# A change to a kernel

A Trainium2 kernel in Tile for eight cores. Each change is traced through the code before it is run; then its result is given, and at the end why.

## The inputs

From the reference program:

~~~python
kernel_name = 'mk_xattn_ffn_d1_seqx_r4_959b85'
~~~

The reference program's inputs, by name, type and shape, before any split over the cores:

~~~text
x: bfloat16 [4, 512, 256]
ctx_512: bfloat16 [4, 1024, 128]
L0_xattn_Wk: bfloat16 [256, 256]
L0_xattn_bk: bfloat16 [256]
L0_xattn_Wq: bfloat16 [256, 256]
L0_xattn_bq: bfloat16 [256]
L0_xattn_Wv: bfloat16 [256, 256]
L0_xattn_bv: bfloat16 [256]
L0_xattn_Wck: bfloat16 [128, 256]
L0_xattn_bck: bfloat16 [256]
L0_xattn_Wcq: bfloat16 [256, 256]
L0_xattn_bcq: bfloat16 [256]
L0_xattn_Wcv: bfloat16 [128, 256]
L0_xattn_bcv: bfloat16 [256]
L0_xattn_Wp: bfloat16 [256, 256]
L0_xattn_bp: bfloat16 [256]
L0_ffn_router_scale: bfloat16 [256]
L0_ffn_router_w: bfloat16 [256, 8]
L0_ffn_gating_w: bfloat16 [8, 2, 512, 256]
L0_ffn_linear_w: bfloat16 [8, 512, 256]
L0_ffn_per_expert_scale: bfloat16 [8]
~~~

## The kernel

This version passes the check below.

~~~python
from concourse import bass, mybir
from concourse.kernels.custom_comms.mesh import tile_mesh_allgather_device
F32 = mybir.dt.float32
BF = mybir.dt.bfloat16
HF = mybir.dt.float16
U32 = mybir.dt.uint32
AF = mybir.ActivationFunctionType
ALU = mybir.AluOpType
AX = mybir.AxisListType
GROUPS = [list(range(8))]
BIG = 65504.0
SHIFT_SELF = 2.0
SHIFT_CROSS = 6.0
def input_shard_spec():
    return {
        "x": (("core_a", "core_b"), None, None),
        "ctx_512": (("core_a", "core_b"), None, None),
        "L0_ffn_gating_w": (("core_a", "core_b", "hbm"), None, None, None),
    }
def bc(ap, dim, n):
    if not isinstance(ap, bass.AP):
        ap = ap[:]
    ap = ap.unsqueeze(dim)
    sh = list(ap.shape)
    sh[dim] = n
    return ap.broadcast_to(sh)
def kernel(tc, ins, outs):
    nc = tc.nc
    out = outs[0]
    PE, V, S, G = nc.tensor, nc.vector, nc.scalar, nc.gpsimd
    pid = nc.partition_id()
    r = pid % 2
    L = lambda n: ins["L0_xattn_" + n]
    FW = lambda n: ins["L0_ffn_" + n]
    with (
        tc.sbuf_pool(name="c", bufs=1) as c,
        tc.sbuf_pool(name="p", bufs=3) as pp,
        tc.psum_pool(name="ps", bufs=2) as psp,
        tc.psum_pool(name="pa", bufs=2) as pap,
        tc.psum_pool(name="pm", bufs=2) as pmp,
    ):
        def slot(dt=F32):
            return psp.tile([128, 2, 512 if dt == F32 else 1024], dt, name="s" + str(dt)[-2:], tag="s")
        def misc(dt=F32):
            return pmp.tile([128, 512 if dt == F32 else 1024], dt, name="m" + str(dt)[-2:], tag="m")
        x_sb = c.tile([128, 4, 256], BF, name="x_sb")
        xv = ins["x"][0].rearrange("(t p) d -> p t d", p=128)
        ctx_sb = c.tile([128, 8, 128], BF, name="ctx_sb")
        W = {}
        for nm in ("Wk", "Wq", "Wcq", "Wck", "Wv", "Wcv", "Wp"):
            W[nm] = c.tile([128, L(nm).shape[0] // 128, 256], BF, name=nm)
        vecs = c.tile([16, 128], BF, name="vecs")
        def ldw(eng, nm):
            eng.dma_start(out=W[nm][:], in_=L(nm).rearrange("(k p) n -> p k n", p=128))
        def ldv(eng, i, t):
            eng.dma_start(out=vecs[2 * i:2 * i + 2, :], in_=t.rearrange("(k p) -> k p", p=128))
        nc.sync.dma_start(out=x_sb[:, 0:2], in_=xv[:, 0:2])
        nc.scalar.dma_start(out=x_sb[:, 2:4], in_=xv[:, 2:4])
        ldv(G, 0, L("bq"))
        ldv(G, 1, L("bk"))
        ldv(G, 2, L("bcq"))
        ldv(G, 3, L("bck"))
        ldw(nc.sync, "Wq")
        ldw(nc.scalar, "Wk")
        nc.sync.dma_start(out=ctx_sb[:], in_=ins["ctx_512"][0].rearrange("(p t) d -> p t d", p=128))
        ldw(nc.scalar, "Wck")
        ldw(nc.sync, "Wcq")
        ldw(nc.sync, "Wv")
        ldw(nc.sync, "Wcv")
        ldv(nc.sync, 4, FW("router_scale"))
        ldv(nc.sync, 5, L("bv"))
        ldv(nc.sync, 6, L("bcv"))
        gw = c.tile([128, 8, 256], BF, name="gw")
        nc.sync.dma_start(out=gw[:], in_=FW("gating_w")[0].rearrange("g (b p) d -> p (g b) d", p=128))
        ldw(nc.sync, "Wp")
        xo = c.tile([128, 2, 256], BF, name="xo")
        xov = ins["x"][0].rearrange("(c p two) d -> two p c d", two=2, p=128)
        nc.sync.dma_start(out=xo[:], in_=xov[bass.ds(r, 1)].squeeze(0))
        bpb = c.tile([128, 256], BF, name="bpb")
        nc.sync.dma_start(out=bpb[:], in_=bc(L("bp"), 0, 128))
        pes = c.tile([128, 8], BF, name="pes")
        nc.sync.dma_start(out=pes[:], in_=bc(FW("per_expert_scale"), 0, 128))
        rw = c.tile([128, 2, 8], BF, name="rw")
        nc.sync.dma_start(out=rw[:], in_=FW("router_w").rearrange("(k p) e -> p k e", p=128))
        lw = c.tile([128, 8, 4, 256], BF, name="lw")
        for e in range(0, 8, 2):
            nc.sync.dma_start(out=lw[:, e:e + 2], in_=FW("linear_w")[e:e + 2].rearrange("e (b p) d -> p e b d", p=128))
        half = c.tile([128, 4], F32, name="half")
        G.memset(half[:], -0.5)
        idf = c.tile([128, 128], F32, name="idf")
        G.memset(idf[:], 1.0)
        G.affine_select(out=idf[:], in_=idf[:], pattern=[[-1, 128]], compare_op=ALU.is_equal, fill=0.0, base=0,
                        channel_multiplier=1)
        identh = c.tile([128, 128], HF, name="identh")
        G.tensor_copy(out=identh[:], in_=idf[:])
        ident = c.tile([128, 128], BF, name="ident")
        G.tensor_copy(out=ident[:], in_=idf[:])
        hm = c.tile([128, 8], F32, name="hm")
        V.tensor_reduce(out=hm[:], in_=idf[:].rearrange("p (h s) -> p h s", s=16), axis=AX.X, op=ALU.add)
        hmask = c.tile([128, 8], HF, name="hmask")
        V.tensor_copy(out=hmask[:], in_=hm[:])
        tri = c.tile([128, 128], F32, name="tri")
        G.memset(tri[:], BIG)
        G.affine_select(out=tri[:], in_=tri[:], pattern=[[1, 128]], compare_op=ALU.is_ge, fill=0.0, base=0,
                        channel_multiplier=-1)
        msk = c.tile([128, 64], HF, name="msk")
        G.tensor_copy(out=msk[:], in_=tri[:, bass.ds(r, 64, step=2)])
        psA = [c.tile([128, 4, 256], HF, name=f"psA{i}") for i in range(2)]
        psB = [c.tile([128, 2, 512], HF, name=f"psB{i}") for i in range(2)]
        for t in psA + psB:
            G.memset(t[:, :, 0:64], 0.0)
        va = c.tile([128, 4, 16, 17], HF, name="va")
        vca = c.tile([128, 8, 16, 17], HF, name="vca")
        G.memset(va[:, :, :, 16:17], 1.0)
        G.memset(vca[:, :, :, 16:17], 1.0)
        io8 = c.tile([128, 8], F32, name="io8")
        G.iota(io8[:], pattern=[[1, 8]], base=0, channel_multiplier=0, allow_small_or_imprecise_dtypes=True)
        def ln_stats(src_list, nm):
            n = len(src_list)
            st = c.tile([128, n, 6], F32, name=nm + "st")
            mv = c.tile([128, n, 2], F32, name=nm + "mv")
            rs = c.tile([128, n], F32, name=nm + "rs")
            ve = c.tile([128, n], F32, name=nm + "ve")
            for t in range(n):
                V.bn_stats(out=st[:, t], in_=src_list[t])
            for t in range(n):
                V.bn_aggr(out=mv[:, t], in_=st[:, t])
            V.tensor_scalar(out=ve[:], in0=mv[:, :, 1], scalar1=1e-5, scalar2=None, op0=ALU.add)
            G.tensor_tensor(out=rs[:], in0=ve[:], in1=half[:, 0:n], op=ALU.pow)
            return mv, rs
        mv1, rs1 = ln_stats([x_sb[:, t] for t in range(4)], "l1")
        xn = c.tile([128, 4, 256], HF, name="xn")
        xnT = c.tile([128, 2, 512], HF, name="xnT")
        for t in range(4):
            V.tensor_scalar(out=xn[:, t], in0=x_sb[:, t], scalar1=mv1[:, t, 0:1], scalar2=rs1[:, t:t + 1],
                            op0=ALU.subtract, op1=ALU.mult)
        for hf in range(2):
            xps = misc(HF)
            for t in range(2):
                for kc in range(2):
                    PE.transpose(xps[:, kc * 256 + t * 128:kc * 256 + t * 128 + 128],
                                 xn[:, 2 * hf + t, kc * 128:(kc + 1) * 128], identh[:])
            src = xps[:, 0:512].rearrange("p (k t) -> p k t", k=2)
            if hf == 0:
                V.tensor_copy(out=xnT[:, :, 0:256], in_=src)
            else:
                S.copy(out=xnT[:, :, 256:512], in_=src)
        vps = misc(BF)
        PE.transpose(vps[:, 0:8], vecs[0:8, :], ident[0:8, 0:8])
        vec = c.tile([128, 8], F32, name="vec")
        V.tensor_copy(out=vec[:], in_=vps[:, 0:8])
        qT = {"s": c.tile([128, 2, 256], HF, name="qTs"), "c": c.tile([128, 2, 256], HF, name="qTc")}
        qz = {"s": c.tile([128, 2, 8, 256], HF, name="qzs"), "c": c.tile([128, 2, 8, 256], HF, name="qzc")}
        kT = c.tile([128, 2, 512], HF, name="kT")
        kcT = c.tile([128, 2, 1024], HF, name="kcT")
        def proj_q(nm, wn, b0, ct, eng, meng):
            qp = misc()
            for kc in range(2):
                PE.matmul(qp[:, 0:256], lhsT=W[wn][:, kc, ct * 128:(ct + 1) * 128],
                          rhs=xnT[:, kc, bass.ds(r, 256, step=2)], start=kc == 0, stop=kc == 1)
            if eng is V:
                V.tensor_scalar(out=qT[nm][:, ct], in0=qp[:, 0:256], scalar1=vec[:, b0 + ct:b0 + ct + 1],
                                scalar2=None, op0=ALU.add)
            else:
                S.activation(out=qT[nm][:, ct], in_=qp[:, 0:256], func=AF.Identity, bias=vec[:, b0 + ct:b0 + ct + 1])
            for h in range(0, 8, 4):
                meng.tensor_tensor(out=qz[nm][:, ct, h:h + 4], in0=bc(qT[nm][:, ct], 1, 4),
                                   in1=bc(hmask[:, h:h + 4], 2, 256), op=ALU.mult)
        def proj_k(ct, eng):
            kp = misc()
            for kc in range(2):
                PE.matmul(kp[:], lhsT=W["Wk"][:, kc, ct * 128:(ct + 1) * 128], rhs=xnT[:, kc], start=kc == 0,
                          stop=kc == 1)
            if eng is V:
                V.tensor_scalar(out=kT[:, ct], in0=kp[:], scalar1=vec[:, 2 + ct:3 + ct], scalar2=None, op0=ALU.add)
            else:
                S.activation(out=kT[:, ct], in_=kp[:], func=AF.Identity, bias=vec[:, 2 + ct:3 + ct])
        proj_q("s", "Wq", 0, 0, V, V)
        proj_k(0, S)
        proj_q("s", "Wq", 0, 1, V, V)
        proj_k(1, S)
        def proj_v(t0):
            vp = misc()
            for t in range(2):
                for kc in range(2):
                    PE.matmul(vp[:, t * 256:(t + 1) * 256], lhsT=xnT[:, kc, (t0 + t) * 128:(t0 + t + 1) * 128],
                              rhs=W["Wv"][:, kc], start=(kc == 0 and t == 0), stop=kc == 1, skip_group_check=True)
            V.tensor_copy(out=va[:, t0:t0 + 2, :, 0:16], in_=vp[:].rearrange("p (t h d) -> p t h d", t=2, d=16))
        proj_v(0)
        proj_v(2)
        ctxT = c.tile([128, 1024], BF, name="ctxT")
        def bg_front():
            cps = misc(BF)
            for t in range(8):
                PE.transpose(cps[:, t * 128:(t + 1) * 128], ctx_sb[:, t], ident[:])
            V.tensor_copy(out=ctxT[:], in_=cps[:])
            yield
            proj_q("c", "Wcq", 4, 0, V, G)
            yield
            for ct in range(2):
                for hf in range(2):
                    kp = misc()
                    PE.matmul(kp[:], lhsT=W["Wck"][:, 0, ct * 128:(ct + 1) * 128],
                              rhs=ctxT[:, hf * 512:(hf + 1) * 512], start=True, stop=True)
                    V.tensor_scalar(out=kcT[:, ct, hf * 512:(hf + 1) * 512], in0=kp[:],
                                    scalar1=vec[:, 6 + ct:7 + ct], scalar2=None, op0=ALU.add)
                    yield
                if ct == 0:
                    proj_q("c", "Wcq", 4, 1, V, G)
                    yield
            for t in range(0, 8, 2):
                vp = misc()
                for j in range(2):
                    PE.matmul(vp[:, j * 256:(j + 1) * 256], lhsT=ctxT[:, (t + j) * 128:(t + j + 1) * 128],
                              rhs=W["Wcv"][:, 0], start=j == 0, stop=True, skip_group_check=True)
                V.tensor_copy(out=vca[:, t:t + 2, :, 0:16], in_=vp[:].rearrange("p (t h d) -> p t h d", t=2, d=16))
                yield
        gmine = c.tile([128, 2048], BF, name="gmine")
        gT = c.tile([128, 8, 2048], BF, name="gT")
        res = c.tile([128, 2, 256], F32, name="res")
        rws = c.tile([128, 2, 2, 8], BF, name="rws")
        def bg_w():
            for kc in range(2):
                gp = misc(BF)
                for b in range(8):
                    PE.transpose(gp[:, b * 128:b * 128 + 128], gw[:, b, kc * 128:(kc + 1) * 128], ident[:])
                V.tensor_copy(out=gmine[:, kc * 1024:(kc + 1) * 1024], in_=gp[:])
                yield
            tile_mesh_allgather_device(tc, gT[:], gmine[:], "R p f -> S p R f", replica_groups=GROUPS)
            vps = misc(BF)
            PE.transpose(vps[:, 0:16], vecs[0:16, :], ident[0:16, 0:16])
            vecb = c.tile([128, 6], BF, name="vecb")
            V.tensor_copy(out=vecb[:], in_=vps[:, 8:14])
            rwf = c.tile([128, 2, 8], F32, name="rwf")
            V.tensor_tensor(out=rwf[:], in0=rw[:], in1=bc(vecb[:, 0:2], 2, 8), op=ALU.mult)
            V.tensor_copy(out=rws[:, :, 0], in_=rwf[:])
            V.tensor_tensor(out=rws[:, :, 1], in0=rwf[:], in1=rws[:, :, 0], op=ALU.subtract)
            for ch in range(2):
                G.tensor_tensor(out=res[:, ch], in0=xo[:, ch], in1=bpb[:], op=ALU.add)
            yield
            rp = misc()
            for j in range(4):
                PE.matmul(rp[:, 0:256], lhsT=vecb[:, 2 + j:3 + j].broadcast_to([128, 128]), rhs=W["Wp"][:, j % 2],
                          start=j == 0, stop=j == 3)
            for ch in range(2):
                V.tensor_tensor(out=res[:, ch], in0=res[:, ch], in1=rp[:, 0:256], op=ALU.add)
            yield
        def score(dst, nm, kt, h, k0, q0, n):
            ct, hh = h // 8, h % 8
            PE.matmul(dst, lhsT=kt[:, ct, k0 * 128:(k0 + 1) * 128], rhs=qz[nm][:, ct, hh, q0:q0 + n], start=True,
                      stop=True, skip_group_check=True)
        class Acc:
            def __init__(self, vt):
                self.t = pap.tile([128, 16, 17], F32, name="av", tag="av")
                self.vt, self.first = vt, True
            def add(self, h, P, kb):
                PE.matmul(self.t[:, h, :], lhsT=P, rhs=self.vt[:, kb, h, :], start=self.first, stop=True,
                          skip_group_check=True)
                self.first = False
        def self_unit(ch, u, acc):
            per = 4 if ch == 0 else 2
            hs = list(range(u * per, (u + 1) * per))
            sp = slot()
            if ch == 0:
                pt = psA[u % 2]
                for i, h in enumerate(hs):
                    o = (i % 2) * 192
                    score(sp[:, i // 2, o:o + 64], "s", kT, h, 1, 64, 64)
                    score(sp[:, i // 2, o + 64:o + 192], "s", kT, h, 0, 0, 128)
                S.activation(out=pt[:, :, 64:256].rearrange("p (a b) c -> p a b c", a=2),
                             in_=sp[:, :, 0:384].rearrange("p a (b c) -> p a b c", b=2), func=AF.Exp, scale=0.25,
                             bias=-SHIFT_SELF)
                kbs = (1, 0)
            else:
                pt = psB[u % 2]
                for i, h in enumerate(hs):
                    score(sp[:, i, 0:64], "s", kT, h, 3, 192, 64)
                    score(sp[:, i, 64:192], "s", kT, h, 2, 128, 128)
                    score(sp[:, i, 192:320], "s", kT, h, 0, 128, 128)
                    score(sp[:, i, 320:448], "s", kT, h, 1, 128, 128)
                S.activation(out=pt[:, :, 64:512], in_=sp[:, :, 0:448], func=AF.Exp, scale=0.25, bias=-SHIFT_SELF)
                kbs = (3, 2, 0, 1)
            dv = pt[:, :, 64:192].rearrange("p h (a b) -> p h a b", a=2)
            V.tensor_tensor(out=dv, in0=dv, in1=bc(bc(msk[:], 1, 2), 1, len(hs)), op=ALU.min)
            return [(acc, h, pt[:, i, 128 * j:128 * j + 128], kb) for i, h in enumerate(hs)
                    for j, kb in enumerate(kbs)]
        def cross_unit(ch, h, acc):
            sp = slot()
            for kb in range(8):
                score(sp[:, kb // 4, (kb % 4) * 128:(kb % 4) * 128 + 128], "c", kcT, h, kb, ch * 128, 128)
            pt = pp.tile([128, 8, 128], HF, name="pc")
            S.activation(out=pt[:].rearrange("p (a b) c -> p a (b c)", a=2), in_=sp[:], func=AF.Exp, scale=0.25,
                         bias=-SHIFT_CROSS)
            return [(acc, h, pt[:, kb], kb) for kb in range(8)]
        pend = []
        def flush(jobs):
            for a, h, P, kb in pend:
                a.add(h, P, kb)
            pend[:] = jobs
        def normalize(acc, nm):
            rc = c.tile([128, 16], F32, name="rc" + nm)
            y = c.tile([128, 16, 16], F32, name="y" + nm)
            V.reciprocal(out=rc[:], in_=acc.t[:, :, 16])
            V.tensor_tensor(out=y[:], in0=acc.t[:, :, 0:16], in1=bc(rc[:], 2, 16), op=ALU.mult)
            return y
        x2 = c.tile([128, 2, 256], F32, name="x2")
        fT = c.tile([128, 2, 256], HF, name="fT")
        fL = c.tile([128, 2, 256], HF, name="fL")
        xs = c.tile([128, 8, 2, 256], HF, name="xs")
        fin = c.tile([128, 2, 256], BF, name="fin")
        def post(ch, ys, yc):
            n = str(ch)
            Q0 = ch * 128
            y = c.tile([128, 256], F32, name="y" + n)
            V.tensor_tensor(out=y[:], in0=ys[:].rearrange("p a b -> p (a b)"),
                            in1=yc[:].rearrange("p a b -> p (a b)"), op=ALU.add)
            yT = c.tile([128, 2, 256], BF, name="yT" + n)
            yp = misc()
            for kc in range(2):
                PE.transpose(yp[:, kc * 128:(kc + 1) * 128], y[:, kc * 128:(kc + 1) * 128], idf[:])
            V.tensor_copy(out=yT[:, 0], in_=yp[:, 0:256])
            V.tensor_tensor(out=yT[:, 1], in0=yp[:, 0:256], in1=yT[:, 0], op=ALU.subtract)
            yield
            op = misc()
            for j in range(4):
                PE.matmul(op[:, 0:256], lhsT=yT[:, j // 2, (j % 2) * 128:(j % 2) * 128 + 128], rhs=W["Wp"][:, j % 2],
                          start=j == 0, stop=j == 3)
            V.tensor_tensor(out=x2[:, ch], in0=op[:, 0:256], in1=res[:, ch], op=ALU.add)
            mv, rs = ln_stats([x2[:, ch]], "l2" + n)
            xf = c.tile([128, 256], F32, name="xf" + n)
            V.tensor_scalar(out=xf[:], in0=x2[:, ch], scalar1=mv[:, 0, 0:1], scalar2=rs[:, 0:1], op0=ALU.subtract,
                            op1=ALU.mult)
            yield
            fp = misc()
            for kc in range(2):
                PE.transpose(fp[:, kc * 128:kc * 128 + 128], xf[:, kc * 128:(kc + 1) * 128], idf[:])
            fpv = fp[:, 0:256].rearrange("p (a b) -> p a b", a=2)
            V.tensor_copy(out=fT[:, :, Q0:Q0 + 128], in_=fpv)
            V.tensor_tensor(out=fL[:, :, Q0:Q0 + 128], in0=fpv, in1=fT[:, :, Q0:Q0 + 128], op=ALU.subtract)
            yield
            lp = misc()
            for j in range(4):
                PE.matmul(lp[:, 0:16], lhsT=(fT, fL)[j // 2][:, j % 2, Q0:Q0 + 128],
                          rhs=rws[:, j % 2].rearrange("p a b -> p (a b)"), start=j == 0, stop=j == 3)
            lg2 = c.tile([128, 2, 8], F32, name="lg2" + n)
            lg = c.tile([128, 8], F32, name="lg" + n)
            V.tensor_copy(out=lg2[:], in_=lp[:, 0:16].rearrange("p (b e) -> p b e", b=2))
            V.tensor_tensor(out=lg[:], in0=lg2[:, 0], in1=lg2[:, 1], op=ALU.add)
            ms = c.tile([128, 2], F32, name="ms" + n)
            V.tensor_tensor(out=ms[:, 0:1], in0=rs[:], in1=rs[:], op=ALU.mult)
            V.tensor_tensor(out=ms[:, 0:1], in0=ms[:, 0:1], in1=mv[:, :, 1], op=ALU.mult)
            V.tensor_scalar(out=ms[:, 0:1], in0=ms[:, 0:1], scalar1=1e-6, scalar2=None, op0=ALU.add)
            G.tensor_tensor(out=ms[:, 1:2], in0=ms[:, 0:1], in1=half[:, 0:1], op=ALU.pow)
            mx = c.tile([128, 8], F32, name="mx" + n)
            mi = c.tile([128, 8], U32, name="mi" + n)
            mif = c.tile([128, 2], F32, name="mif" + n)
            V.max(out=mx[:], in_=lg[:])
            V.max_index(out=mi[:], in_max=mx[:], in_values=lg[:])
            V.tensor_copy(out=mif[:], in_=mi[:, 0:2])
            dd = c.tile([128, 1], F32, name="dd" + n)
            V.tensor_tensor(out=dd[:], in0=mx[:, 0:1], in1=mx[:, 1:2], op=ALU.subtract)
            V.tensor_tensor(out=dd[:], in0=dd[:], in1=ms[:, 1:2], op=ALU.mult)
            th = c.tile([128, 1], F32, name="th" + n)
            S.activation(out=th[:], in_=dd[:], func=AF.Tanh, scale=1.0 / 32.0)
            c2 = c.tile([128, 2], F32, name="c2" + n)
            V.tensor_scalar(out=c2[:, 0:1], in0=th[:], scalar1=0.5, scalar2=0.5, op0=ALU.mult, op1=ALU.add)
            V.tensor_scalar(out=c2[:, 1:2], in0=th[:], scalar1=-0.5, scalar2=0.5, op0=ALU.mult, op1=ALU.add)
            oh = c.tile([128, 2, 8], F32, name="oh" + n)
            for k in range(2):
                V.tensor_scalar(out=oh[:, k], in0=io8[:], scalar1=mif[:, k:k + 1], scalar2=c2[:, k:k + 1],
                                op0=ALU.is_equal, op1=ALU.mult)
            cwf = c.tile([128, 8], F32, name="cwf" + n)
            cw = c.tile([128, 8], BF, name="cw" + n)
            V.tensor_tensor(out=cwf[:], in0=oh[:, 0], in1=oh[:, 1], op=ALU.add)
            V.tensor_tensor(out=cw[:], in0=cwf[:], in1=pes[:], op=ALU.mult)
            yield
            for e0 in (0, 4):
                cb = misc()
                for e in range(4):
                    PE.matmul(cb[:, e * 128:e * 128 + 128], lhsT=cw[:, e0 + e:e0 + e + 1].broadcast_to([128, 128]),
                              rhs=ident[:], start=True, stop=True, skip_group_check=True)
                V.tensor_tensor(out=xs[:, e0:e0 + 4, :, Q0:Q0 + 128], in0=bc(fT[:, :, Q0:Q0 + 128], 1, 4),
                                in1=bc(cb[:].rearrange("p (e t) -> p e t", e=4), 2, 2), op=ALU.mult)
                yield
        def gate(dst, e, g, hb, ch, first):
            for kc in range(2):
                w0 = kc * 1024 + g * 512 + hb * 128
                PE.matmul(dst, lhsT=gT[:, e, w0:w0 + 128],
                          rhs=(fT[:, kc] if g == 0 else xs[:, e, kc])[:, ch * 128:(ch + 1) * 128],
                          start=(kc == 0 and first), stop=kc == 1, skip_group_check=True)
        GA = c.tile([128, 8, 2, 4, 128], BF, name="GA")
        def gates_bg(ch):
            for e in range(8):
                for g in range(2):
                    gp = misc()
                    for hb in range(4):
                        gate(gp[:, hb * 128:(hb + 1) * 128], e, g, hb, ch, hb == 0)
                    V.tensor_copy(out=GA[:, e, g], in_=gp[:].rearrange("p (a b) -> p a b", a=4))
                    yield
        def down(acc, at, e, last):
            for hb in range(4):
                PE.matmul(acc, lhsT=at[:, hb], rhs=lw[:, e, hb], start=(e == 0 and hb == 0), stop=(last and hb == 3),
                          skip_group_check=True)
        def finish(ch, acc):
            V.tensor_tensor(out=fin[:, ch], in0=acc, in1=x2[:, ch], op=ALU.add)
        def run(*gens):
            for g in gens:
                yield from g
        def step(g, n=1):
            for _ in range(n):
                next(g, None)
        bg = run(bg_front(), bg_w())
        aS = [Acc(va), None]
        for u in range(4):
            flush(self_unit(0, u, aS[0]))
            step(bg, 2)
        aS[1] = Acc(va)
        for u in range(8):
            flush(self_unit(1, u, aS[1]))
            if u == 0:
                ys0 = normalize(aS[0], "s0")
            step(bg, 1)
        for _ in bg:
            pass
        aC = [Acc(vca), None]
        for h in range(16):
            flush(cross_unit(0, h, aC[0]))
            if h == 0:
                ys1 = normalize(aS[1], "s1")
        aC[1] = Acc(vca)
        bg = None
        for h in range(16):
            flush(cross_unit(1, h, aC[1]))
            if h == 0:
                yc0 = normalize(aC[0], "c0")
                bg = run(post(0, ys0, yc0), gates_bg(0))
            else:
                step(bg, 2)
        flush([])
        for _ in bg:
            pass
        yc1 = normalize(aC[1], "c1")
        pB = post(1, ys1, yc1)
        oA = pap.tile([128, 256], F32, name="oA", tag="av")
        at = c.tile([128, 8, 4, 128], BF, name="at")
        gel = c.tile([128, 8, 4, 128], BF, name="gel")
        for e in range(0, 8, 2):
            step(pB, 1)
            S.activation(out=gel[:, e:e + 2], in_=GA[:, e:e + 2, 0], func=AF.Gelu_apprx_tanh)
            V.tensor_tensor(out=at[:, e:e + 2], in0=GA[:, e:e + 2, 1], in1=gel[:, e:e + 2], op=ALU.mult)
            for j in range(2):
                down(oA[:], at[:, e + j], e + j, e + j == 7)
        finish(0, oA[:])
        for _ in pB:
            pass
        oB = pap.tile([128, 256], F32, name="oB", tag="av")
        prev = None
        for e in range(8):
            gp = slot()
            for g in range(2):
                for hb in range(4):
                    gate(gp[:, g, hb * 128:(hb + 1) * 128], e, g, hb, 1, hb == 0)
            ge = pp.tile([128, 512], BF, name="ge")
            S.activation(out=ge[:], in_=gp[:, 0], func=AF.Gelu_apprx_tanh)
            a2 = pp.tile([128, 4, 128], BF, name="a2")
            V.tensor_tensor(out=a2[:].rearrange("p a b -> p (a b)"), in0=gp[:, 1], in1=ge[:], op=ALU.mult)
            if prev is not None:
                down(oB[:], prev, e - 1, False)
            prev = a2
        down(oB[:], prev, 7, True)
        finish(1, oB[:])
        every = c.tile([128, 8, 512], BF, name="every")
        tile_mesh_allgather_device(tc, every[:], fin[:].rearrange("p a b -> p (a b)"), "R p f -> S p R f",
                                   replica_groups=GROUPS)
        ov = out.rearrange("b (c p two) d -> p b two c d", two=2, p=128)
        for b in range(4):
            for two in range(2):
                nc.sync.dma_start(out=ov[:, b, two], in_=every[:, 2 * b + two].rearrange("p (c d) -> p c d", c=2))
~~~

## The check

Each version is built for the chip and then run in the instruction-level simulator with its race detector on. The run must end, and the outputs must be finite and agree with the reference within bounds. A version can fail by a data race, a semaphore race, a deadlock, NaN or inf, wrong values, a read of memory that it has not written, or a refusal by the build. The simulator fills memory that was never written with NaN and refuses most reads of bytes that still belong to an earlier tile. Tile gives a tile its slot at its first write; tiles of one tag take their slots in the order in which the code first writes them, while other ready work may be reordered; a deadlock over slots is found when the kernel is built.

## Change 1, to the kernel above

~~~diff
--- before.py
+++ after.py
@@ -34,10 +34,11 @@
     FW = lambda n: ins["L0_ffn_" + n]
     with (
         tc.sbuf_pool(name="c", bufs=1) as c,
-        tc.sbuf_pool(name="p", bufs=3) as pp,
-        tc.psum_pool(name="ps", bufs=2) as psp,
-        tc.psum_pool(name="pa", bufs=2) as pap,
-        tc.psum_pool(name="pm", bufs=2) as pmp,
+        tc.sbuf_pool(name="p", bufs=4) as pp,
+        tc.psum_pool(name="ps", bufs=3) as psp,
+        tc.psum_pool(name="pa", bufs=1) as pap,
+        tc.psum_pool(name="pm", bufs=1) as pmp,
+        tc.manual_schedule(engines={mybir.EngineType.PE, mybir.EngineType.Activation}),
     ):
         def slot(dt=F32):
             return psp.tile([128, 2, 512 if dt == F32 else 1024], dt, name="s" + str(dt)[-2:], tag="s")
@@ -56,14 +57,14 @@
             eng.dma_start(out=vecs[2 * i:2 * i + 2, :], in_=t.rearrange("(k p) -> k p", p=128))
         nc.sync.dma_start(out=x_sb[:, 0:2], in_=xv[:, 0:2])
         nc.scalar.dma_start(out=x_sb[:, 2:4], in_=xv[:, 2:4])
-        ldv(G, 0, L("bq"))
-        ldv(G, 1, L("bk"))
-        ldv(G, 2, L("bcq"))
-        ldv(G, 3, L("bck"))
+        nc.sync.dma_start(out=ctx_sb[:], in_=ins["ctx_512"][0].rearrange("(p t) d -> p t d", p=128))
+        ldv(nc.scalar, 0, L("bq"))
+        ldv(nc.scalar, 1, L("bk"))
+        ldv(nc.sync, 2, L("bcq"))
+        ldv(nc.sync, 3, L("bck"))
+        ldw(nc.scalar, "Wck")
         ldw(nc.sync, "Wq")
-        ldw(nc.scalar, "Wk")
-        nc.sync.dma_start(out=ctx_sb[:], in_=ins["ctx_512"][0].rearrange("(p t) d -> p t d", p=128))
-        ldw(nc.scalar, "Wck")
+        ldw(nc.sync, "Wk")
         ldw(nc.sync, "Wcq")
         ldw(nc.sync, "Wv")
         ldw(nc.sync, "Wcv")
@@ -91,30 +92,30 @@
         G.memset(idf[:], 1.0)
         G.affine_select(out=idf[:], in_=idf[:], pattern=[[-1, 128]], compare_op=ALU.is_equal, fill=0.0, base=0,
                         channel_multiplier=1)
-        identh = c.tile([128, 128], HF, name="identh")
-        G.tensor_copy(out=identh[:], in_=idf[:])
         ident = c.tile([128, 128], BF, name="ident")
         G.tensor_copy(out=ident[:], in_=idf[:])
-        hm = c.tile([128, 8], F32, name="hm")
-        V.tensor_reduce(out=hm[:], in_=idf[:].rearrange("p (h s) -> p h s", s=16), axis=AX.X, op=ALU.add)
-        hmask = c.tile([128, 8], HF, name="hmask")
-        V.tensor_copy(out=hmask[:], in_=hm[:])
-        tri = c.tile([128, 128], F32, name="tri")
-        G.memset(tri[:], BIG)
-        G.affine_select(out=tri[:], in_=tri[:], pattern=[[1, 128]], compare_op=ALU.is_ge, fill=0.0, base=0,
-                        channel_multiplier=-1)
+        identh = c.tile([128, 128], HF, name="identh")
+        pmask = c.tile([128, 2], F32, name="pmask")
         msk = c.tile([128, 64], HF, name="msk")
-        G.tensor_copy(out=msk[:], in_=tri[:, bass.ds(r, 64, step=2)])
-        psA = [c.tile([128, 4, 256], HF, name=f"psA{i}") for i in range(2)]
-        psB = [c.tile([128, 2, 512], HF, name=f"psB{i}") for i in range(2)]
-        for t in psA + psB:
-            G.memset(t[:, :, 0:64], 0.0)
+        psA = [c.tile([128, 4, 256], HF, name=f"psA{i}") for i in range(4)]
+        psB = [c.tile([128, 2, 512], HF, name=f"psB{i}") for i in range(4)]
         va = c.tile([128, 4, 16, 17], HF, name="va")
         vca = c.tile([128, 8, 16, 17], HF, name="vca")
-        G.memset(va[:, :, :, 16:17], 1.0)
-        G.memset(vca[:, :, :, 16:17], 1.0)
         io8 = c.tile([128, 8], F32, name="io8")
-        G.iota(io8[:], pattern=[[1, 8]], base=0, channel_multiplier=0, allow_small_or_imprecise_dtypes=True)
+        def late_consts():
+            G.tensor_copy(out=identh[:], in_=idf[:])
+            tri = c.tile([128, 128], F32, name="tri")
+            G.memset(tri[:], BIG)
+            G.affine_select(out=tri[:], in_=tri[:], pattern=[[1, 128]], compare_op=ALU.is_ge, fill=0.0, base=0,
+                            channel_multiplier=-1)
+            G.tensor_copy(out=msk[:], in_=tri[:, bass.ds(r, 64, step=2)])
+            G.memset(va[:, :, :, 16:17], 1.0)
+            for t in psA:
+                G.memset(t[:, :, 0:64], 0.0)
+            G.memset(vca[:, :, :, 16:17], 1.0)
+            for t in psB:
+                G.memset(t[:, :, 0:64], 0.0)
+            G.iota(io8[:], pattern=[[1, 8]], base=0, channel_multiplier=0, allow_small_or_imprecise_dtypes=True)
         def ln_stats(src_list, nm):
             n = len(src_list)
             st = c.tile([128, n, 6], F32, name=nm + "st")
@@ -129,56 +130,68 @@
             G.tensor_tensor(out=rs[:], in0=ve[:], in1=half[:, 0:n], op=ALU.pow)
             return mv, rs
         mv1, rs1 = ln_stats([x_sb[:, t] for t in range(4)], "l1")
+        late_consts()
+        for par in range(2):
+            V.tensor_reduce(out=pmask[:, par:par + 1],
+                            in_=idf[:].rearrange("p (j two s) -> p two j s", two=2, s=16)[:, par], axis=AX.XY,
+                            op=ALU.add)
+        vps = misc(BF)
+        PE.transpose(vps[:, 0:8], vecs[0:8, :], ident[0:8, 0:8])
+        vec = c.tile([128, 8], F32, name="vec")
+        V.tensor_copy(out=vec[:], in_=vps[:, 0:8])
+        cps = pap.tile([128, 1024], BF, name="cps", tag="av")
+        for t in range(8):
+            PE.transpose(cps[:, t * 128:(t + 1) * 128], ctx_sb[:, t], ident[:])
+        ctxT = c.tile([128, 1024], BF, name="ctxT")
+        S.copy(out=ctxT[:], in_=cps[:])
+        qz = {"s": c.tile([128, 2, 2, 256], HF, name="qzs"), "c": c.tile([128, 2, 2, 256], HF, name="qzc")}
+        kT = c.tile([128, 2, 512], HF, name="kT")
+        kcT = c.tile([128, 2, 1024], HF, name="kcT")
+        kp0 = slot()
+        for hf in range(2):
+            PE.matmul(kp0[:, hf], lhsT=W["Wck"][:, 0, 0:128], rhs=ctxT[:, hf * 512:(hf + 1) * 512], start=True,
+                      stop=True)
+        S.activation(out=kcT[:, 0].rearrange("p (a b) -> p a b", a=2), in_=kp0[:], func=AF.Identity,
+                     bias=vec[:, 6:7])
         xn = c.tile([128, 4, 256], HF, name="xn")
         xnT = c.tile([128, 2, 512], HF, name="xnT")
         for t in range(4):
             V.tensor_scalar(out=xn[:, t], in0=x_sb[:, t], scalar1=mv1[:, t, 0:1], scalar2=rs1[:, t:t + 1],
                             op0=ALU.subtract, op1=ALU.mult)
+        xps = slot(HF)
         for hf in range(2):
-            xps = misc(HF)
             for t in range(2):
                 for kc in range(2):
-                    PE.transpose(xps[:, kc * 256 + t * 128:kc * 256 + t * 128 + 128],
+                    PE.transpose(xps[:, hf, kc * 256 + t * 128:kc * 256 + t * 128 + 128],
                                  xn[:, 2 * hf + t, kc * 128:(kc + 1) * 128], identh[:])
-            src = xps[:, 0:512].rearrange("p (k t) -> p k t", k=2)
+            src = xps[:, hf, 0:512].rearrange("p (k t) -> p k t", k=2)
             if hf == 0:
                 V.tensor_copy(out=xnT[:, :, 0:256], in_=src)
             else:
                 S.copy(out=xnT[:, :, 256:512], in_=src)
-        vps = misc(BF)
-        PE.transpose(vps[:, 0:8], vecs[0:8, :], ident[0:8, 0:8])
-        vec = c.tile([128, 8], F32, name="vec")
-        V.tensor_copy(out=vec[:], in_=vps[:, 0:8])
-        qT = {"s": c.tile([128, 2, 256], HF, name="qTs"), "c": c.tile([128, 2, 256], HF, name="qTc")}
-        qz = {"s": c.tile([128, 2, 8, 256], HF, name="qzs"), "c": c.tile([128, 2, 8, 256], HF, name="qzc")}
-        kT = c.tile([128, 2, 512], HF, name="kT")
-        kcT = c.tile([128, 2, 1024], HF, name="kcT")
-        def proj_q(nm, wn, b0, ct, eng, meng):
-            qp = misc()
+        def mm_q(dst, wn, ct):
             for kc in range(2):
-                PE.matmul(qp[:, 0:256], lhsT=W[wn][:, kc, ct * 128:(ct + 1) * 128],
-                          rhs=xnT[:, kc, bass.ds(r, 256, step=2)], start=kc == 0, stop=kc == 1)
-            if eng is V:
-                V.tensor_scalar(out=qT[nm][:, ct], in0=qp[:, 0:256], scalar1=vec[:, b0 + ct:b0 + ct + 1],
-                                scalar2=None, op0=ALU.add)
+                PE.matmul(dst, lhsT=W[wn][:, kc, ct * 128:(ct + 1) * 128], rhs=xnT[:, kc, bass.ds(r, 256, step=2)],
+                          start=kc == 0, stop=kc == 1, skip_group_check=True)
+        def ev_q(nm, src, b0, ct):
+            for par in range(2):
+                V.tensor_scalar(out=qz[nm][:, par, ct], in0=src, scalar1=vec[:, b0 + ct:b0 + ct + 1],
+                                scalar2=pmask[:, par:par + 1], op0=ALU.add, op1=ALU.mult)
+        def mm_k(dst, ct):
+            for kc in range(2):
+                PE.matmul(dst, lhsT=W["Wk"][:, kc, ct * 128:(ct + 1) * 128], rhs=xnT[:, kc], start=kc == 0,
+                          stop=kc == 1)
+        qps = slot()
+        kps = slot()
+        for ct in range(2):
+            mm_q(qps[:, ct, 0:256], "Wq", ct)
+            ev_q("s", qps[:, ct, 0:256], 0, ct)
+            mm_k(kps[:, ct], ct)
+            if ct == 0:
+                S.activation(out=kT[:, ct], in_=kps[:, ct], func=AF.Identity, bias=vec[:, 2 + ct:3 + ct])
             else:
-                S.activation(out=qT[nm][:, ct], in_=qp[:, 0:256], func=AF.Identity, bias=vec[:, b0 + ct:b0 + ct + 1])
-            for h in range(0, 8, 4):
-                meng.tensor_tensor(out=qz[nm][:, ct, h:h + 4], in0=bc(qT[nm][:, ct], 1, 4),
-                                   in1=bc(hmask[:, h:h + 4], 2, 256), op=ALU.mult)
-        def proj_k(ct, eng):
-            kp = misc()
-            for kc in range(2):
-                PE.matmul(kp[:], lhsT=W["Wk"][:, kc, ct * 128:(ct + 1) * 128], rhs=xnT[:, kc], start=kc == 0,
-                          stop=kc == 1)
-            if eng is V:
-                V.tensor_scalar(out=kT[:, ct], in0=kp[:], scalar1=vec[:, 2 + ct:3 + ct], scalar2=None, op0=ALU.add)
-            else:
-                S.activation(out=kT[:, ct], in_=kp[:], func=AF.Identity, bias=vec[:, 2 + ct:3 + ct])
-        proj_q("s", "Wq", 0, 0, V, V)
-        proj_k(0, S)
-        proj_q("s", "Wq", 0, 1, V, V)
-        proj_k(1, S)
+                V.tensor_scalar(out=kT[:, ct], in0=kps[:, ct], scalar1=vec[:, 2 + ct:3 + ct], scalar2=None,
+                                op0=ALU.add)
         def proj_v(t0):
             vp = misc()
             for t in range(2):
@@ -186,28 +199,17 @@
                     PE.matmul(vp[:, t * 256:(t + 1) * 256], lhsT=xnT[:, kc, (t0 + t) * 128:(t0 + t + 1) * 128],
                               rhs=W["Wv"][:, kc], start=(kc == 0 and t == 0), stop=kc == 1, skip_group_check=True)
             V.tensor_copy(out=va[:, t0:t0 + 2, :, 0:16], in_=vp[:].rearrange("p (t h d) -> p t h d", t=2, d=16))
-        proj_v(0)
-        proj_v(2)
-        ctxT = c.tile([128, 1024], BF, name="ctxT")
         def bg_front():
-            cps = misc(BF)
-            for t in range(8):
-                PE.transpose(cps[:, t * 128:(t + 1) * 128], ctx_sb[:, t], ident[:])
-            V.tensor_copy(out=ctxT[:], in_=cps[:])
-            yield
-            proj_q("c", "Wcq", 4, 0, V, G)
-            yield
-            for ct in range(2):
-                for hf in range(2):
-                    kp = misc()
-                    PE.matmul(kp[:], lhsT=W["Wck"][:, 0, ct * 128:(ct + 1) * 128],
-                              rhs=ctxT[:, hf * 512:(hf + 1) * 512], start=True, stop=True)
-                    V.tensor_scalar(out=kcT[:, ct, hf * 512:(hf + 1) * 512], in0=kp[:],
-                                    scalar1=vec[:, 6 + ct:7 + ct], scalar2=None, op0=ALU.add)
-                    yield
-                if ct == 0:
-                    proj_q("c", "Wcq", 4, 1, V, G)
-                    yield
+            proj_v(0)
+            yield
+            qp = misc()
+            mm_q(qp[:, 0:256], "Wcq", 0)
+            ev_q("c", qp[:, 0:256], 4, 0)
+            yield
+            qp = misc()
+            mm_q(qp[:, 0:256], "Wcq", 1)
+            ev_q("c", qp[:, 0:256], 4, 1)
+            yield
             for t in range(0, 8, 2):
                 vp = misc()
                 for j in range(2):
@@ -215,6 +217,16 @@
                               rhs=W["Wcv"][:, 0], start=j == 0, stop=True, skip_group_check=True)
                 V.tensor_copy(out=vca[:, t:t + 2, :, 0:16], in_=vp[:].rearrange("p (t h d) -> p t h d", t=2, d=16))
                 yield
+            for hf in range(2):
+                kp = misc()
+                PE.matmul(kp[:], lhsT=W["Wck"][:, 0, 128:256], rhs=ctxT[:, hf * 512:(hf + 1) * 512], start=True,
+                          stop=True)
+                V.tensor_scalar(out=kcT[:, 1, hf * 512:(hf + 1) * 512], in0=kp[:], scalar1=vec[:, 7:8],
+                                scalar2=None, op0=ALU.add)
+                yield
+        def bg_late():
+            proj_v(2)
+            yield
         gmine = c.tile([128, 2048], BF, name="gmine")
         gT = c.tile([128, 8, 2048], BF, name="gT")
         res = c.tile([128, 2, 256], F32, name="res")
@@ -246,57 +258,71 @@
                 V.tensor_tensor(out=res[:, ch], in0=res[:, ch], in1=rp[:, 0:256], op=ALU.add)
             yield
         def score(dst, nm, kt, h, k0, q0, n):
-            ct, hh = h // 8, h % 8
-            PE.matmul(dst, lhsT=kt[:, ct, k0 * 128:(k0 + 1) * 128], rhs=qz[nm][:, ct, hh, q0:q0 + n], start=True,
-                      stop=True, skip_group_check=True)
+            ct, jj, par = h // 8, (h % 8) // 2, h % 2
+            PE.matmul(dst, lhsT=kt[32 * jj:32 * jj + 32, ct, k0 * 128:(k0 + 1) * 128],
+                      rhs=qz[nm][32 * jj:32 * jj + 32, par, ct, q0:q0 + n], start=True, stop=True,
+                      skip_group_check=True, tile_position=(32 * jj, 0))
         class Acc:
             def __init__(self, vt):
                 self.t = pap.tile([128, 16, 17], F32, name="av", tag="av")
                 self.vt, self.first = vt, True
-            def add(self, h, P, kb):
-                PE.matmul(self.t[:, h, :], lhsT=P, rhs=self.vt[:, kb, h, :], start=self.first, stop=True,
-                          skip_group_check=True)
-                self.first = False
-        def self_unit(ch, u, acc):
-            per = 4 if ch == 0 else 2
-            hs = list(range(u * per, (u + 1) * per))
-            sp = slot()
-            if ch == 0:
-                pt = psA[u % 2]
-                for i, h in enumerate(hs):
-                    o = (i % 2) * 192
-                    score(sp[:, i // 2, o:o + 64], "s", kT, h, 1, 64, 64)
-                    score(sp[:, i // 2, o + 64:o + 192], "s", kT, h, 0, 0, 128)
-                S.activation(out=pt[:, :, 64:256].rearrange("p (a b) c -> p a b c", a=2),
-                             in_=sp[:, :, 0:384].rearrange("p a (b c) -> p a b c", b=2), func=AF.Exp, scale=0.25,
-                             bias=-SHIFT_SELF)
-                kbs = (1, 0)
-            else:
-                pt = psB[u % 2]
-                for i, h in enumerate(hs):
-                    score(sp[:, i, 0:64], "s", kT, h, 3, 192, 64)
-                    score(sp[:, i, 64:192], "s", kT, h, 2, 128, 128)
-                    score(sp[:, i, 192:320], "s", kT, h, 0, 128, 128)
-                    score(sp[:, i, 320:448], "s", kT, h, 1, 128, 128)
-                S.activation(out=pt[:, :, 64:512], in_=sp[:, :, 0:448], func=AF.Exp, scale=0.25, bias=-SHIFT_SELF)
-                kbs = (3, 2, 0, 1)
+            def run(self, jobs):
+                for h, P, kb in jobs:
+                    PE.matmul(self.t[:, h, :], lhsT=P, rhs=self.vt[:, kb, h, :], start=self.first, stop=True,
+                              skip_group_check=True)
+                    self.first = False
+        def hd(ct, jj, par):
+            return 8 * ct + 2 * jj + par
+        def do_exp(o, i, shift):
+            S.activation(out=o, in_=i, func=AF.Exp, scale=0.25, bias=-shift)
+        def domask(pt, n):
             dv = pt[:, :, 64:192].rearrange("p h (a b) -> p h a b", a=2)
-            V.tensor_tensor(out=dv, in0=dv, in1=bc(bc(msk[:], 1, 2), 1, len(hs)), op=ALU.min)
-            return [(acc, h, pt[:, i, 128 * j:128 * j + 128], kb) for i, h in enumerate(hs)
-                    for j, kb in enumerate(kbs)]
-        def cross_unit(ch, h, acc):
-            sp = slot()
-            for kb in range(8):
-                score(sp[:, kb // 4, (kb % 4) * 128:(kb % 4) * 128 + 128], "c", kcT, h, kb, ch * 128, 128)
-            pt = pp.tile([128, 8, 128], HF, name="pc")
-            S.activation(out=pt[:].rearrange("p (a b) c -> p a (b c)", a=2), in_=sp[:], func=AF.Exp, scale=0.25,
-                         bias=-SHIFT_CROSS)
-            return [(acc, h, pt[:, kb], kb) for kb in range(8)]
-        pend = []
-        def flush(jobs):
-            for a, h, P, kb in pend:
-                a.add(h, P, kb)
-            pend[:] = jobs
+            V.tensor_tensor(out=dv, in0=dv, in1=bc(bc(msk[:], 1, 2), 1, n), op=ALU.min)
+        def pair_selfA(ct):
+            sl = [slot(), slot()]
+            for part in range(2):
+                for par in range(2):
+                    for jj in range(4):
+                        h, o = hd(ct, jj, par), par * 192
+                        d = sl[jj // 2][:, jj % 2]
+                        if part == 0:
+                            score(d[:, o + 64:o + 192], "s", kT, h, 0, 0, 128)
+                        else:
+                            score(d[:, o:o + 64], "s", kT, h, 1, 64, 64)
+            res = []
+            for u in range(2):
+                pt = psA[2 * ct + u]
+                do_exp(pt[:, :, 64:256].rearrange("p (a b) c -> p a b c", a=2),
+                       sl[u][:, :, 0:384].rearrange("p a (b c) -> p a b c", b=2), SHIFT_SELF)
+                domask(pt, 4)
+                res.append([(hd(ct, 2 * u + i // 2, i % 2), pt[:, i, 128 * j:128 * j + 128], 1 - j)
+                            for i in range(4) for j in range(2)])
+            return res
+        def pair_selfB(ct, par):
+            sl = [slot(), slot()]
+            for o, n, kb, q0 in ((64, 128, 2, 128), (192, 128, 0, 128), (320, 128, 1, 128), (0, 64, 3, 192)):
+                for jj in range(4):
+                    score(sl[jj // 2][:, jj % 2, o:o + n], "s", kT, hd(ct, jj, par), kb, q0, n)
+            res = []
+            for u in range(2):
+                pt = psB[2 * par + u]
+                do_exp(pt[:, :, 64:512], sl[u][:, :, 0:448], SHIFT_SELF)
+                domask(pt, 2)
+                res.append([(hd(ct, 2 * u + i, par), pt[:, i, 128 * j:128 * j + 128], kb)
+                            for i in range(2) for j, kb in enumerate((3, 2, 0, 1))])
+            return res
+        def pair_cross(ch, ct, par, kh):
+            sl = [slot(), slot()]
+            for k in range(4):
+                for jj in range(4):
+                    score(sl[jj // 2][:, jj % 2, k * 128:(k + 1) * 128], "c", kcT, hd(ct, jj, par), kh * 4 + k,
+                          ch * 128, 128)
+            res = []
+            for u in range(2):
+                pt = pp.tile([128, 2, 4, 128], HF, name="pc")
+                do_exp(pt[:].rearrange("p a b c -> p a (b c)"), sl[u][:], SHIFT_CROSS)
+                res.append([(hd(ct, 2 * u + i, par), pt[:, i, k], kh * 4 + k) for i in range(2) for k in range(4)])
+            return res
         def normalize(acc, nm):
             rc = c.tile([128, 16], F32, name="rc" + nm)
             y = c.tile([128, 16, 16], F32, name="y" + nm)
@@ -390,13 +416,14 @@
                           start=(kc == 0 and first), stop=kc == 1, skip_group_check=True)
         GA = c.tile([128, 8, 2, 4, 128], BF, name="GA")
         def gates_bg(ch):
+            gb = pmp.tile([128, 2, 2, 128], F32, name="gb", tag="m")
             for e in range(8):
                 for g in range(2):
-                    gp = misc()
-                    for hb in range(4):
-                        gate(gp[:, hb * 128:(hb + 1) * 128], e, g, hb, ch, hb == 0)
-                    V.tensor_copy(out=GA[:, e, g], in_=gp[:].rearrange("p (a b) -> p a b", a=4))
-                    yield
+                    for hp in range(2):
+                        for b in range(2):
+                            gate(gb[:, hp, b], e, g, 2 * hp + b, ch, b == 0)
+                        V.tensor_copy(out=GA[:, e, g, 2 * hp:2 * hp + 2], in_=gb[:, hp])
+                        yield "g"
         def down(acc, at, e, last):
             for hb in range(4):
                 PE.matmul(acc, lhsT=at[:, hb], rhs=lw[:, e, hb], start=(e == 0 and hb == 0), stop=(last and hb == 3),
@@ -406,54 +433,58 @@
         def run(*gens):
             for g in gens:
                 yield from g
-        def step(g, n=1):
-            for _ in range(n):
-                next(g, None)
-        bg = run(bg_front(), bg_w())
-        aS = [Acc(va), None]
-        for u in range(4):
-            flush(self_unit(0, u, aS[0]))
-            step(bg, 2)
-        aS[1] = Acc(va)
-        for u in range(8):
-            flush(self_unit(1, u, aS[1]))
-            if u == 0:
-                ys0 = normalize(aS[0], "s0")
-            step(bg, 1)
-        for _ in bg:
+        def step(n=1):
+            while n > 0:
+                n -= 1 if next(bg[0], "end") == "g" else 2
+        pairs = []
+        for ch in range(2):
+            if ch == 0:
+                pairs += [("s0", lambda ct=ct: pair_selfA(ct)) for ct in range(2)]
+            else:
+                pairs += [("s1", lambda ct=ct, par=par: pair_selfB(ct, par)) for ct in range(2) for par in range(2)]
+            pairs += [("c%d" % ch, lambda ch=ch, ct=ct, par=par, kh=kh: pair_cross(ch, ct, par, kh))
+                      for ct in range(2) for par in range(2) for kh in range(2)]
+        bg = [run(bg_front(), bg_w(), bg_late())]
+        prev, acc, cur, ys = None, None, None, {}
+        def retire(p, n):
+            nonlocal acc, cur
+            key, js = p
+            if key != cur:
+                if cur is not None:
+                    ys[cur] = normalize(acc, cur)
+                    if cur == "c0":
+                        for _ in bg[0]:
+                            pass
+                        bg[0] = run(post(0, ys["s0"], ys["c0"]), gates_bg(0))
+                acc, cur = Acc(va if key[0] == "s" else vca), key
+            acc.run(js[0])
+            step(n)
+            acc.run(js[1])
+            step(n)
+        for key, fn in pairs:
+            js = fn()
+            if prev is not None:
+                retire(prev, 2)
+            prev = (key, js)
+        retire(prev, 2)
+        for _ in bg[0]:
             pass
-        aC = [Acc(vca), None]
-        for h in range(16):
-            flush(cross_unit(0, h, aC[0]))
-            if h == 0:
-                ys1 = normalize(aS[1], "s1")
-        aC[1] = Acc(vca)
-        bg = None
-        for h in range(16):
-            flush(cross_unit(1, h, aC[1]))
-            if h == 0:
-                yc0 = normalize(aC[0], "c0")
-                bg = run(post(0, ys0, yc0), gates_bg(0))
-            else:
-                step(bg, 2)
-        flush([])
-        for _ in bg:
-            pass
-        yc1 = normalize(aC[1], "c1")
-        pB = post(1, ys1, yc1)
+        ys["c1"] = normalize(acc, "c1")
+        pB = post(1, ys["s1"], ys["c1"])
         oA = pap.tile([128, 256], F32, name="oA", tag="av")
         at = c.tile([128, 8, 4, 128], BF, name="at")
         gel = c.tile([128, 8, 4, 128], BF, name="gel")
         for e in range(0, 8, 2):
-            step(pB, 1)
             S.activation(out=gel[:, e:e + 2], in_=GA[:, e:e + 2, 0], func=AF.Gelu_apprx_tanh)
             V.tensor_tensor(out=at[:, e:e + 2], in0=GA[:, e:e + 2, 1], in1=gel[:, e:e + 2], op=ALU.mult)
+        for e in range(0, 8, 2):
+            next(pB, None)
             for j in range(2):
                 down(oA[:], at[:, e + j], e + j, e + j == 7)
         finish(0, oA[:])
         for _ in pB:
             pass
-        oB = pap.tile([128, 256], F32, name="oB", tag="av")
+        oB = slot()[:, 0, 0:256]
         prev = None
         for e in range(8):
             gp = slot()
@@ -465,10 +496,10 @@
             a2 = pp.tile([128, 4, 128], BF, name="a2")
             V.tensor_tensor(out=a2[:].rearrange("p a b -> p (a b)"), in0=gp[:, 1], in1=ge[:], op=ALU.mult)
             if prev is not None:
-                down(oB[:], prev, e - 1, False)
+                down(oB, prev, e - 1, False)
             prev = a2
-        down(oB[:], prev, 7, True)
-        finish(1, oB[:])
+        down(oB, prev, 7, True)
+        finish(1, oB)
         every = c.tile([128, 8, 512], BF, name="every")
         tile_mesh_allgather_device(tc, every[:], fin[:].rearrange("p a b -> p (a b)"), "R p f -> S p R f",
                                    replica_groups=GROUPS)
~~~

### Trace

1. Hunks in the diff's order.
- Pools: `p` goes 3 to 4, `ps` 2 to 3, `pa` 2 to 1, `pm` 2 to 1; `tc.manual_schedule` covers PE and Activation.
- Loads: queue and order of the bias vectors, `Wk`, `Wck` and `ctx_sb`.
- Constants: `hmask` gives way to `pmask` [128,2]; `psA` and `psB` go from two tiles each to four; the GpSimd memsets move into `late_consts()`.
- Front: `cps` is on tag `av`; `kp0`, `xps`, `qps`, `kps` are on tag `s`; `qz` shrinks to [128,2,2,256].
- `proj_v(0)` and `proj_v(2)` leave the main line for `bg_front` and `bg_late`.
- `score` contracts over 32 partitions with `tile_position=(32 * jj, 0)`; `Acc.run` replaces `add`; `pair_selfA`, `pair_selfB`, `pair_cross` replace the units.
- `gates_bg` holds one `gb` tile on tag `m` and yields "g".
- The driver becomes `pairs`, `retire` and a new `step`; `oB` moves to tag `s`.

2. PSUM space. A `slot()` is 2 × 2048 B, two banks, and three of them make 6. Tag `av` takes at most 2048 B (`cps`), one bank, and tag `m` one bank. The total is 8 banks, and the Trainium skill gives 8 banks per partition. It fits exactly.

3. SBUF. `psA` and `psB` add four tiles of 2048 B, +8192 B. The two `qz` go from 8192 B to 2048 B each, -12288 B, and the `qT` tiles disappear. A fourth buffer for `pc`, `ge` and `a2` adds 2048 + 1024 + 1024 = 4096 B. No growth results.

4. Do row tiles share a bank? Heads jj = 0..3 go to `sl[jj // 2][:, jj % 2]`: jj 0 and 1 in the two banks of the first slot, 2 and 3 in the two banks of the second. Each row tile keeps a bank of its own inside a pair, and the three score functions use the same index. The Trainium skill forbids different row tiles in one bank at once; the index `jj % 2` with two slots keeps that rule.

5. Is the 32-row score the same sum? Head h = 8ct + 2jj + par occupies partitions 32jj + 16par onward. `pmask[:, par]` sums the identity over `p (j two s)` at two = par, which is 1 on those 16 rows of each 32. `ev_q` adds the bias and multiplies by that mask, so the other head's rows contribute zero. Operands start at 32jj, equal to the row tile position.

6. Slots in the front. `kp0`, `xps`, `qps`, `kps` are four tiles over three slots. `kps` waits for the `S.activation` that reads `kp0`, which precedes it on Activation and depends on `ctxT` and `vec` only. No cycle.

7. `late_consts` writes `identh` before the `xn` transposes, `msk` before `domask`, and `va[:, :, :, 16:17]` = 1.0. It does not touch columns 0:16 of `va`. Who writes those, and when?

8. The only writer is `V.tensor_copy(out=va[:, t0:t0 + 2, :, 0:16], ...)` in `proj_v`. The calls at top level are removed. `proj_v(0)` is now the first body of `bg_front`, a generator, and `bg = [run(bg_front(), bg_w(), bg_late())]` runs nothing until `next` is called. The only `next(bg[0], ...)` in the pair loop is in `step`; the drains are later.

9. First trips of the driver.
- Trip 0: `js = pair_selfA(0)`; `prev` is None, so no `retire`.
- Trip 1: `js = pair_selfA(1)`; `retire(prev, 2)` with key "s0". `cur` is None, so `Acc(va)` is made. Then `acc.run(js[0])` comes first, and `step(n)` only after it.

`js[0]` holds heads 0..3 with kb = 1 and 0, and its matmul takes `rhs=self.vt[:, kb, h, :]`, 17 columns of `va[:, 0..1]`. At this point `proj_v` has not been called. Sixteen of the seventeen columns were never written; only the ones column was.

10. Can scheduling repair it? Dependencies follow the order in which the code issues accesses: the matmul is a read issued before the `tensor_copy`, so the later write has to wait for the read. PE is also under manual schedule in program order. The value matmuls therefore run before the copy on every schedule.

11. Is the same lag present elsewhere? With n = 2 and a yield of None, n falls by 2, so each `step(2)` makes one advance and each `retire` two. Before `retire` of the first cross pair (trip 3), four advances are done: `proj_v(0)`, q 0, q 1, `vca` tiles 0 and 1. Its `acc.run(js[0])` reads kb = 0..3, while `vca[:, 2:4]` is written by the fifth advance, after that run. This is a second premature read.

12. Score inputs of cross pairs. Pair 2 is formed after two advances, with `qz["c"]` ct 0 written. Pair 6 (ct = 1) is formed after five retires, ten advances; `kcT[:, 1]` needs nine. That one closes by two advances, since with kh = 0 it reads only the first half of `kcT[:, 1]`, which needs eight.

13. `proj_v(2)` in `bg_late`, needed for "s1" with kb 2 and 3: the drain `for _ in bg[0]` at the end of "c0" runs before the "s1" `Acc`. That is in time.

14. Single-slot tags. `normalize` of the old `acc` is issued before the first matmul of the new one, so tag `av` turns over. `gb` is first written after `post(0)` has finished its `misc` tiles and is drained before `post(1)`. `oB` is first written after `gp` of e = 0 and e = 1, taking the third slot, and `gp` of e = 2 follows the release of e = 0. No deadlock appears.

15. Weighing. The read of `va` columns 0:16 in step 9 is certain on every schedule and is the earliest fault; the `vca` read in step 11 comes later. The bytes hold the simulator's NaN fill, so NaN in the accumulator, reciprocal product and output would be the consequence. The cause, and the first event, is a matmul reading memory never written. The forecast is failure by an unwritten read, with NaN as its nearest alternative description.

Verdict before the run: it reads memory that it has not written, or goes out of bounds (chance of passing: 4 in 100).

### Result

The version read memory that it had not written, or went out of bounds.

~~~text
concourse.bass_interp.WorkerFailure: Worker process crashed during simulation: 1 (exit code 1), 3 (exit code 1), 4 (exit code 1), 5 (exit code 1), 6 (exit code 1), 7 (exit code 1)
Worker 1 raised RuntimeError: Attempt to read data for sbuf tensor va_178 (id: 36) accessed memory that's partially uninitialized
(The other workers' errors are in this exception's `raised`, and on stderr.)
~~~

## Trying a fix

Steps 8 and 9 found it: `va_178` is `va`, whose columns 0:16 `acc.run(js[0])` reads before `step(n)` reaches `proj_v(0)`. Putting each `step(n)` before its run supplies that write and cures step 11's `vca` read too; hoisting `proj_v(0)` alone would not directly address the order.

~~~diff
--- before.py
+++ after.py
@@ -458,8 +458,8 @@
                         bg[0] = run(post(0, ys["s0"], ys["c0"]), gates_bg(0))
                 acc, cur = Acc(va if key[0] == "s" else vca), key
+            step(n)
             acc.run(js[0])
             step(n)
             acc.run(js[1])
-            step(n)
         for key, fn in pairs:
             js = fn()
~~~

One advance precedes the first `va` read. Before the first two cross retires' runs, five and seven advances are done, covering `vca` blocks 0..3 and 4..7. Pair formation still has two advances for `qz["c"]` and ten for `kcT[:, 1]`. No tile or space is added. The remaining risk is a hidden fault in the manual order or one-slot tags; the new order adds no visible cycle. Chance of passing: 87 in 100.

The patched version passed the check.

The run confirms that one advance before each run puts the writes of `va` and `vca` ahead of their readers; it was not run on a chip. The patch cures the fault and gives up the old place of the background work, behind each value run. "hoisting `proj_v(0)` alone would not directly address the order" is false: a call before the loop issues that copy first. If the `yield` after it leaves `bg_front` too, the four advances before the first cross `retire` reach `vca[:, 2:4]`, and the six before the second reach `vca[:, 6:8]`. This was not run.

## Why change 1 failed

The deciding rule is the code's issue order plus the stated check on unwritten memory: Tile keeps a read ahead of a write that is issued later.

In the kernel before the change, `proj_v(0)` and `proj_v(2)` were called at top level, so both copies into `va` were issued before the attention loop.

The output on a chip would be wrong too (not run): the matmuls would multiply whatever those SBUF bytes held, since the copy comes after them.

The trace in hindsight. The forecast was right. Steps 8 to 10 decided it. Step 1 is too broad on one hunk, since the GpSimd memsets of `half` and `idf` stay where they were. The "only" in step 6 is false, because the matmuls into `kp0` also need the load of `W["Wck"]`; that load waits for none of the four tiles, so there is still no cycle. The second fault, in step 11, is real on the code, but no run showed it, because the first stopped the simulation. The patched version lacks it: five advances come before the first cross run and cover `vca[:, 0:4]`, and seven before the first kh = 1 run cover the rest. Step 10's remark on PE order under `manual_schedule` leans on behaviour not printed, but the read-before-write dependency suffices without it. The result settles the choice in step 15 between NaN and a refused read: the read was refused.

To carry over. When a direct call that writes a buffer is moved into a generator advanced by a driver loop, count the advances made before each first read, and check whether the consumer is issued before or after the step in that trip.
